# A change to a kernel

A Trainium2 kernel in raw Bass. Each change is traced through the code before it is run; then its result is given, and at the end why.

## The inputs

From the reference program:

~~~python
kernel_name = 'mk_lm_tower_d2_tok_ids768_r4_9e1ddc'
~~~

The reference program's inputs, by name, type and shape:

~~~text
x: int32 [8, 256]
L0_tok_quantum_params: float32 [8000, 3, 6, 2]
L0_tok_post_w: float32 [192, 6]
L0_tok_post_b: float32 [192]
L0_attn_wqkv_r: float32 [48, 144]
L0_attn_wqkv_i: float32 [48, 144]
L0_attn_wqkv_j: float32 [48, 144]
L0_attn_wqkv_k: float32 [48, 144]
L0_attn_wp_r: float32 [48, 48]
L0_attn_wp_i: float32 [48, 48]
L0_attn_wp_j: float32 [48, 48]
L0_attn_wp_k: float32 [48, 48]
L0_attn_bp: float32 [192]
L0_ffn_fc1_w: float32 [768, 192]
L0_ffn_fc1_b: float32 [768]
L0_ffn_fc2_w: float32 [192, 768]
L0_ffn_fc2_b: float32 [192]
L0_ffn_gate_pair: float32 [6, 2, 192]
L0_ffn_atom_in_w: float32 [5, 768, 192]
L0_ffn_atom_in_b: float32 [5, 768]
L0_ffn_atom_out_w: float32 [5, 192, 768]
L0_ffn_atom_out_b: float32 [5, 192]
L0_ffn_balance_bias: float32 [6, 2]
L1_ffn_router_w: float32 [192, 8]
L1_ffn_w_gate: float32 [8, 192, 192]
L1_ffn_w_up: float32 [8, 192, 192]
L1_ffn_w_down: float32 [8, 192, 192]
L1_ffn_ws_gate: float32 [192, 768]
L1_ffn_ws_up: float32 [192, 768]
L1_ffn_ws_down: float32 [768, 192]
L1_ffn_sg_w: float32 [192, 1]
L1_ffn_sg_b: float32 [1]
~~~

## The kernel

This version passes the check below. Parts that the changes do not touch are left out, as marked.

~~~python
import math
from contextlib import ExitStack
import numpy as np
import concourse.bass as bass
from concourse import mybir
from concourse.alu_op_type import AluOpType as ALU
F32 = mybir.dt.float32
F32R = mybir.dt.float32r
I32 = mybir.dt.int32
ACT = mybir.ActivationFunctionType
AX = mybir.AxisListType
P = 128
B, SEQ, D = 8, 256, 192
TPB = SEQ // P
NT = B * TPB
DA, DB = P, D - P
NQ, NL = 6, 3
NANG = NL * 2 * NQ
# ... lines 19 to 27 left out
def angle(layer, rz, q0=0, n=NQ):
    at = (2 * layer + rz) * NQ + q0
    return slice(at, at + n)
class Chain:
    def __init__(self, eng, sem):
        self.eng, self.sem, self.n = eng, sem, 0
# ... lines 34 to 50 left out
def statistics_on_vector(eng, link, sem, buf, stage):
# ... lines 52 to 55 left out
    link(eng.scalar_tensor_tensor(nmr[:, :], mv[:, :, 0], -1.0, rstd[:, :], ALU.mult, ALU.mult))
# ... lines 57 to 65 left out
def circuit_on_vector(eng, link, sem, buf):
    v = eng
    T16 = NT
    theta, red, sn, cs = buf["theta"], buf["red"], buf["sn"], buf["cs"]
    R, ZM, XP, W, U, M = buf["R"], buf["ZM"], buf["XP"], buf["W"], buf["U"], buf["M"]
    E, PP, TZ, G, OZ, OX, evp = buf["E"], buf["PP"], buf["TZ"], buf["G"], buf["OZ"], buf["OX"], buf["evp"]
    def mul(o, a, b):
        link(v.tensor_tensor(o, a, b, ALU.mult))
    def add(o, a, b):
        link(v.tensor_tensor(o, a, b, ALU.add))
    def neg(o, a):
        link(v.tensor_scalar(o, a, -1.0, None, ALU.mult))
    def wide(a, shape):
        return a.broadcast_to(shape)
    link(v.memset(W[:, :, :, :], 0.0))
    link(v.memset(evp[:, :, :], 0.0))
    link(v.memset(evp[:, :, NQ:NQ + 1], 1.0))
    v_theta = theta[:, :, :]
    v.wait_ge(sem["theta_in"], 16 * NT)
    link(v.tensor_scalar(red[:, 1, :, :].rearrange("p c t -> p t c"), v_theta, 1.0 / TWO_PI, ROUND, ALU.mult, ALU.add))
    link(v.tensor_scalar(red[:, 1, :, :], red[:, 1, :, :], -ROUND, None, ALU.add))
    link(v.scalar_tensor_tensor(red[:, 0, :, :].rearrange("p c t -> p t c"), red[:, 1, :, :].rearrange("p c t -> p t c"),
                                -TWO_PI_HI, v_theta, ALU.mult, ALU.add))
    link(v.scalar_tensor_tensor(red[:, 0, :, :], red[:, 1, :, :], -TWO_PI_LO, red[:, 0, :, :], ALU.mult, ALU.add))
    link(v.tensor_scalar(red[:, 0, :, :], red[:, 0, :, :], PI_SAFE, -PI_SAFE, ALU.min, ALU.max))
    link(v.scalar_tensor_tensor(red[:, 1, :, :], red[:, 0, :, :], -1.0, red[:, 0, :, :], ALU.mult, ALU.min))
    v.tensor_scalar(red[:, 1, :, :], red[:, 1, :, :], math.pi / 2, None, ALU.add).then_inc(sem["angles_ready"], 1)
    v.wait_ge(sem["trig_ready"], 2)
    mul(R[:, 0, :, :], sn[:, angle(0, 0), :], cs[:, angle(0, 1), :])
    mul(R[:, 1, :, :], sn[:, angle(0, 0), :], sn[:, angle(0, 1), :])
    link(v.tensor_copy(R[:, 2, :, :], cs[:, angle(0, 0), :]))
    neg(R[:, 3, :, :], R[:, 1, :, :])
    neg(R[:, 4, :, :], R[:, 0, :, :])
    rX, rY, rZ, nrY, nrX = (R[:, i, :, :] for i in range(5))
    link(v.tensor_copy(ZM[:, 0, :, :], cs[:, angle(1, 0), :]))
    neg(ZM[:, 1, :, :], sn[:, angle(1, 0), :])
    neg(ZM[:, 2, :, :], sn[:, angle(1, 0), :])
    link(v.tensor_copy(ZM[:, 3, :, :], cs[:, angle(1, 0), :]))
    zZ, zX = ZM[:, 0, :, :], ZM[:, 1, :, :]
# ... lines 105 to 112 stand in the diff
    mul(TZ[:, 0, :], TZ[:, 1, :], rZ[:, 3, :])
    mul(W[:, 1, 8:0:-2, :], zX[:, 1:5, :], rX[:, 2:6, :])
    link(v.tensor_copy(W[:, 3, 8:0:-2, :], zZ[:, 1:5, :]))
    mul(G[:, 0:4, :], zZ[:, 1:5, :], rZ[:, 2:6, :])
    mul(W[:, 0, 9:1:-2, :], G[:, 0:4, :], TZ[:, :, :])
    mul(G[:, 0:4, :], zX[:, 1:5, :], nrY[:, 2:6, :])
    mul(W[:, 2, 9:1:-2, :], G[:, 0:4, :], TZ[:, :, :])
    link(v.tensor_copy(W[:, 1, 0, :], zX[:, 4, :]))
    mul(W[:, 3, 0, :], zZ[:, 4, :], rX[:, 5, :])
    mul(W[:, 0, 1, :], zZ[:, 4, :], rY[:, 5, :])
    mul(W[:, 2, 1, :], zX[:, 4, :], rZ[:, 5, :])
    mul(W[:, 1:3, 10, :], XP[:, 0:2, 1, :], wide(rX[:, 2, :].unsqueeze(1), [P, 2, T16]))
    link(v.tensor_copy(W[:, 3, 10, :], xZ[:, 1, :]))
    mul(W[:, 0, 11, :], xZ[:, 1, :], rZ[:, 2, :])
    mul(W[:, 1, 11, :], xY[:, 1, :], rY[:, 2, :])
    mul(W[:, 2, 11, :], xX[:, 1, :], nrY[:, 2, :])
    def contract(q, n):
        mul(M[:, 0:2, 0:n, :], W[:, 1::-1, 0:n, :], wide(rX[:, q, :].unsqueeze(1).unsqueeze(1), [P, 2, n, T16]))
        add(U[:, 3:0:-2, 0:n, :], W[:, 0:2, 0:n, :], M[:, 0:2, 0:n, :])
        mul(M[:, 0:2, 0:n, :], W[:, 2:4, 0:n, :], wide(R[:, 1:3, q, :].unsqueeze(2), [P, 2, n, T16]))
        mul(M[:, 2:4, 0:n, :], W[:, 2:4, 0:n, :], wide(R[:, 2:4, q, :].unsqueeze(2), [P, 2, n, T16]))
        add(U[:, 0:3:2, 0:n, :], M[:, 0:4:2, 0:n, :], M[:, 1:4:2, 0:n, :])
    for q in (3, 2, 1):
        n = 4 + 2 * (3 - q)
        contract(q + 1, n)
        mul(W[:, :, 0:n, :], U[:, :, 0:n, :], wide(ZM[:, :, q, :].unsqueeze(2), [P, 4, n, T16]))
    contract(1, 12)
    mul(M[:, 0:2, :, :], U[:, 0:4:3, :, :], wide(rZ[:, 0, :].unsqueeze(1).unsqueeze(1), [P, 2, 12, T16]))
    add(E[:, 0:2, :, :], U[:, 3::-3, :, :], M[:, 0:2, :, :])
    mul(M[:, 0:2, :, :], U[:, 1:3, :, :], wide(R[:, 0:2, 0, :].unsqueeze(2), [P, 2, 12, T16]))
    add(E[:, 2, :, :], M[:, 0, :, :], M[:, 1, :, :])
    mul(M[:, 0:2, :, :], U[:, 1:3, :, :], wide(R[:, 1:5:3, 0, :].unsqueeze(2), [P, 2, 12, T16]))
    add(E[:, 3, :, :], M[:, 0, :, :], M[:, 1, :, :])
    E_I, E_Z, E_X, E_Y = (E[:, i, :, :] for i in range(4))
    X4, Y4, I4, Z4, P1, T1 = 0, 1, 2, 3, 10, 11
    def dot(o, pairs, g=0):
        for n, (a, b) in enumerate(pairs):
            mul(o if n == 0 else G[:, g, :], a, b)
            if n:
                add(o, o, G[:, g, :])
    mul(G[:, 0:4, :], E_X[:, 8:0:-2, :], wide(zX[:, 0, :].unsqueeze(1), [P, 4, T16]))
    mul(G[:, 4:8, :], E_Z[:, 9:1:-2, :], wide(zZ[:, 0, :].unsqueeze(1), [P, 4, T16]))
    add(OZ[:, 1:5, :], G[:, 0:4, :], G[:, 4:8, :])
    dot(OZ[:, 0, :], [(zZ[:, 5, :], E_I[:, Z4, :]), (zX[:, 5, :], E_X[:, X4, :])])
    dot(G[:, 1, :], [(zX[:, 0, :], E_X[:, Z4, :]), (zZ[:, 0, :], E_Z[:, I4, :])])
    mul(G[:, 2, :], zX[:, 0, :], E_I[:, X4, :])
# ... lines 159 to 164 stand in the diff
    link(v.memset(PP[:, 2, 3, :], 0.0))
    pA, pB, pD = G[:, 8:12, :], G[:, 12:16, :], G[:, 16:20, :]
    pC = PP[:, 0, :, :]
    t0, t1 = G[:, 0:4, :], G[:, 4:8, :]
    vI, vX, vY, vZ = (G[:, 20 + 4 * i:24 + 4 * i, :] for i in range(4))
    mul(pA, PP[:, 0, :, :], rX[:, 2:6, :])
    mul(t0, PP[:, 1, :, :], rY[:, 2:6, :])
    mul(t1, PP[:, 2, :, :], rZ[:, 2:6, :])
    add(pB, t0, t1)
    mul(t0, PP[:, 1, :, :], rZ[:, 2:6, :])
    mul(t1, PP[:, 2, :, :], nrY[:, 2:6, :])
    add(pD, t0, t1)
    mul(vI, xZ[:, 1:5, :], pB)
    mul(vZ, xZ[:, 1:5, :], pA)
    mul(t0, xX[:, 1:5, :], pC)
    mul(t1, nxY[:, 1:5, :], pD)
    add(vX, t0, t1)
    mul(t0, xY[:, 1:5, :], pC)
    mul(t1, xX[:, 1:5, :], pD)
    add(vY, t0, t1)
    mul(t0, vX, rX[:, 1:5, :])
    add(pA, vI, t0)
    mul(t0, vY, rY[:, 1:5, :])
    mul(t1, vZ, rZ[:, 1:5, :])
    add(pB, t0, t1)
    CZ = G[:, 36:40, :]
    link(v.tensor_copy(CZ[:, 0, :], rZ[:, 0, :]))
    for q in (1, 2, 3):
        mul(CZ[:, q, :], CZ[:, q - 1, :], rZ[:, q, :])
    mul(t0[:, 0:3, :], pB[:, 0:3, :], CZ[:, 0:3, :])
    add(OX[:, 1:4, :], pA[:, 0:3, :], t0[:, 0:3, :])
    s = [G[:, 40 + i, :] for i in range(8)]
    mul(s[0], pA[:, 3, :], rX[:, 1, :])
    mul(s[0], s[0], rX[:, 0, :])
    mul(s[1], rZ[:, 3, :], rZ[:, 2, :])
    mul(s[1], s[1], pB[:, 3, :])
    mul(s[1], s[1], nrY[:, 1, :])
    mul(s[1], s[1], rY[:, 0, :])
    add(OX[:, 4, :], s[0], s[1])
    mul(s[0], xY[:, 4, :], rY[:, 5, :])
    mul(s[0], s[0], rX[:, 4, :])
    mul(s[1], xZ[:, 4, :], rZ[:, 5, :])
    add(s[0], s[0], s[1])
    mul(s[1], xX[:, 4, :], nrY[:, 5, :])
    mul(s[1], s[1], rY[:, 4, :])
# ... lines 210 to 250 stand in the diff
HG = 4
SROW = 3 * 32 + HD
BIAS_ROWS = 2
VBLK = 32
QSIGN = [[1, -1, -1, -1], [1, 1, -1, 1], [1, 1, 1, -1], [1, -1, 1, 1]]
VSIGN = [[1, 1, 1, 1], [1, -1, 1, -1], [1, -1, -1, 1], [1, 1, -1, -1]]
LSIGN = [[1, 1, 1, 1], [-1, 1, -1, 1], [-1, 1, 1, -1], [-1, -1, 1, 1]]
NQKV = 2 * NU * P + D
NMAX, NEXP = 3, 2
BANK_MAX, BANK_EXP, BANK_AV, BANK_MISC = 0, NMAX, NMAX + NEXP, 6
VSLOT = 4
LEAD_X, LEAD_U, LEAD_V = -12, -11, -6
LAG_MAX, LAG_EXP, LAG_AV = 8, 10, 11
LAG_PAIR, LAG_OT, LAG_PROJ = 13, 20, 22
STEPS = range(LEAD_X, NH * (B - 1) + LAG_PROJ + 1)
def head_at(s, lag):
    n = s - lag
    return (n // NH, n % NH) if 0 <= n < NH * B else None
def misc_items(s):
    items = []
    if (s - LAG_MAX) % NH == 0 and 0 <= (s - LAG_MAX) // NH < B:
        items.append(("max", (s - LAG_MAX) // NH))
# ... lines 273 to 292 left out
def attention_on_tensor(nc, eng, sem, buf, ps):
    use = misc_uses()
    W, xa, xb = buf["wqkv"], buf["xa"], buf["xb"]
    QK, VS, PT, OTs, ident = buf["QK"], buf["VS"], buf["PT"], buf["OTs"], buf["ident"]
    def do_misc(item):
# ... lines 298 to 301 left out
        if kind == "x":
            eng.wait_ge(sem["xn_ready"], b + 1)
# ... lines 304 to 307 left out
        elif kind == "u":
            u = item[2]
            if u == 0:
                eng.wait_ge(sem["xs_half"], b + 1)
# ... lines 312 to 326 left out
        elif kind == "max":
            eng.wait_ge(sem["mx_done"], 4 * NH * (b + 1))
            for t in range(TPB):
                ins = eng.transpose(misc[0:NC * NH, P * t:P * t + P], buf["mx"][:, b % 2, t, :], ident[:, :])
# ... lines 331 to 336 left out
        elif kind == "proj":
            eng.wait_ge(sem["ot_half"], b + 1)
# ... lines 339 to 344 left out
        ins.then_inc(sem["misc_full"], 1)
    def scores_for_max(b, h, k):
# ... lines 347 to 350 left out
        for c in (2 * cp, 2 * cp + 1):
            ins = eng.matmul(ps[:, BANK_MAX + n % NMAX, SEQ * (c % 2):SEQ * (c % 2) + SEQ],
                             QK[0:SROW, b % 2, c, h, P * t:P * t + P], QK[0:SROW, b % 2, NC, h, :],
                             start=True, stop=True)
        ins.then_inc(sem["p1_full"], 1)
    def scores_for_exp(b, h, k):
# ... lines 357 to 360 left out
        eng.matmul(ps[:, BANK_EXP + n % NEXP, :], QK[0:SROW + BIAS_ROWS, b % 2, NC, h, P * t:P * t + P],
                   QK[0:SROW + BIAS_ROWS, b % 2, 2 * cp:2 * cp + 2, h, :], start=True, stop=True).then_inc(sem["p2_full"], 1)
    def values(b, h):
        n = NH * b + h
        if h == 0:
            eng.wait_ge(sem["vs_half"], b + 1)
# ... lines 367 to 370 left out
        for t in range(TPB):
            for c in range(NC):
# ... lines 373 to 377 left out
    eng.wait_ge(sem["vs_clear"], 1)
# ... lines 379 to 402 left out
def attention_on_scalar(nc, eng, sem, buf, ps):
    use = misc_uses()
    VS, PT, OTs, HL = buf["VS"], buf["PT"], buf["OTs"], buf["HL"]
    def do_misc(item):
        n, kind, b = use[item], item[0], item[1]
        misc = ps[:, BANK_MISC + n % 2, :]
        if kind in ("x", "u", "v", "ot"):
            eng.wait_ge(sem["misc_full"], n + 1)
        if kind == "x":
            if b:
                eng.wait_ge(sem["misc_full"], use[("v", b - 1)] + 1)
            eng.activation(buf["xa"][:, 0, :], misc[:, 0:SEQ], ACT.Copy).then_inc(sem["hi_ready"], 1)
            eng.activation(buf["xb"][0:DB, :], misc[0:DB, SEQ:2 * SEQ], ACT.Copy).then_inc(sem["hi_ready"], 1)
        elif kind == "u":
# ... lines 417 to 420 left out
            eng.activation(HL[:, b % 2, 0, u, :, :].rearrange("p g n -> p (g n)"), misc, ACT.Copy).then_inc(sem["hi_ready"], 1)
        elif kind == "v":
            if b >= VSLOT:
                eng.wait_ge(sem["av_full"], NH * (b - VSLOT + 1))
            for t in range(TPB):
                src = misc[:, D * t:D * t + D].rearrange("p (h a e) -> p h a e", h=NH, e=QD)
                eng.activation(VS[:, b % VSLOT, t, :, :, 0:QD], src, ACT.Copy)\
                   .then_inc(sem["vs_half"] if t == 0 else sem[f"misc_free{n % 2}"], 1)
        elif kind == "ot":
            eng.activation(buf["ot"][:, 0:SEQ], misc[:, 0:SEQ], ACT.Copy).then_inc(sem["ot_half"], 1)
# ... lines 431 to 440 left out
    def copy_out(b, h):
        n = NH * b + h
        eng.wait_ge(sem["av_full"], n + 1)
        if n >= 4:
            m = n - 4
            eng.wait_ge(sem["misc_full"], use[("pair", m // NH, m % NH // 2)] + 1)
# ... lines 447 to 463 left out
def attention_on_vector(nc, eng, link, sem, buf, ps):
# ... lines 465 to 467 left out
    def hi(n=1):
        hi_seen[0] += n
        eng.wait_ge(sem["hi_ready"], hi_seen[0])
    def normalize(b):
        if b >= 2:
            eng.wait_ge(sem["misc_full"], use[("x", b - 2)] + 1)
        for t in range(TPB):
            k = TPB * b + t
            ins = eng.tensor_scalar(buf["xn"][:, b % 2, t, :], H[:, k, :], buf["rstd"][:, k:k + 1], buf["nmr"][:, k:k + 1],
                                    ALU.mult, ALU.add)
            if t < TPB - 1:
                link(ins)
            else:
                ins.then_inc(sem["xn_ready"], 1)
    def do_misc(item):
        n, kind, b = use[item], item[0], item[1]
        misc, free = ps[:, BANK_MISC + n % 2, :], sem[f"misc_free{n % 2}"]
        if kind == "x":
            hi(2)
            eng.tensor_tensor(buf["xa"][:, 1, :], misc[:, 0:SEQ], buf["xa"][:, 0, :].bitcast(F32), ALU.subtract).then_inc(sem["xs_half"], 1)
            eng.tensor_tensor(buf["xb"][DB:P, :], misc[0:DB, SEQ:2 * SEQ], buf["xb"][0:DB, :].bitcast(F32),
                              ALU.subtract).then_inc(free, 1)
        elif kind == "u":
# ... lines 491 to 493 left out
            eng.tensor_tensor(halves[1], misc, halves[0].bitcast(F32), ALU.subtract).then_inc(free, 1)
        elif kind == "pair":
            k = item[2]
            eng.wait_ge(sem["misc_full"], n + 1)
            G = misc.rearrange("p (g e) -> p g e", e=8)
            link(eng.reciprocal(buf["rec"][:, :], G[:, 0:64:NC, QD]))
            link(eng.tensor_tensor(buf["rs"][:, :, :, :], buf["rec"][:, :].rearrange("p (k c) -> p k c", c=NC).unsqueeze(3).broadcast_to([P, 4, NC, NC]),
                                   buf["vsign"][:, :, :].unsqueeze(1).broadcast_to([P, 4, NC, NC]), ALU.mult))
            TM = buf["TM"]
            eng.tensor_tensor(TM[:, :, :, :, :].rearrange("p c k a e -> p k c a e"),
                              G[:, :, 0:QD].rearrange("p (k c a) e -> p k c a e", c=NC, a=NC),
                              buf["rs"][:, :, :, :].unsqueeze(4).broadcast_to([P, 4, NC, NC, QD]), ALU.mult).then_inc(free, 1)
            wait_misc_done(eng, sem, n)
            T0, T1, T2, T3 = (TM[:, c, :, :, :] for c in range(NC))
            f = lambda a: a.rearrange("p k (x y) e -> p (k x) y e", y=2)
            link(eng.tensor_tensor(f(T0), f(T0), f(T1)[:, :, ::-1, :], ALU.add))
            g = lambda a: a.rearrange("p k (x y) e -> p k x (y e)", y=2)
            link(eng.tensor_tensor(g(T0), g(T0), g(T2)[:, :, ::-1, :], ALU.add))
            if b and k == 0:
                eng.wait_ge(sem["misc_full"], use[("ot", b - 1)] + 1)
            dst = buf["o"][:, :, 2 * HD * k:2 * HD * k + 2 * HD].rearrange("p t (h a e) -> p h t a e", h=2, a=NC)
# ... lines 515 to 517 left out
        elif kind == "max":
            eng.wait_ge(sem["misc_full"], n + 1)
            if b:
                eng.wait_ge(sem["nm_in"], 32 * b)
            M = NC * NH
            eng.tensor_scalar(buf["nm"][0:M, 0, :], misc[0:M, 0:SEQ], -1.0, None, ALU.mult).then_inc(sem["nm_ready"], 1)
            eng.wait_ge(sem["nm_ready"], b + 1)
            eng.scalar_tensor_tensor(buf["nm"][0:M, 1, :], misc[0:M, 0:SEQ], -1.0, buf["nm"][0:M, 0, :].bitcast(F32),
                                     ALU.mult, ALU.subtract).then_inc(free, 1)
        elif kind == "proj":
            eng.wait_ge(sem["misc_full"], n + 1)
# ... lines 529 to 533 left out
    def maximum(b, h, k):
        t, cp = k // 2, k % 2
        n = 4 * (NH * b + h) + k
        if b >= 2 and h == 0 and k == 0:
            eng.wait_ge(sem["misc_full"], use[("max", b - 2)] + 1)
        eng.wait_ge(sem["p1_full"], n + 1)
        eng.reduce_max(buf["mx"][:, b % 2, t, :].rearrange("p (c h) -> p c h", h=NH)[:, 2 * cp:2 * cp + 2, h],
                       ps[:, BANK_MAX + n % NMAX, :].rearrange("p (c n) -> p c n", c=2), AX.X).then_inc(sem["mx_done"], 1)
    normalize(0)
    for s in STEPS:
        m = head_at(s, 0)
        items = misc_items(s)
        if m:
            for k in range(3):
                maximum(*m, k)
        for item in items[:1]:
            do_misc(item)
        if m:
            maximum(*m, 3)
        for item in items[1:]:
            do_misc(item)
        if (s - LEAD_X) % NH == NH - 2 and (s - LEAD_X) // NH + 1 < B:
            normalize((s - LEAD_X) // NH + 1)
# ... lines 557 to 563 stand in the diff
            eng.wait_ge(sem["nm_ready"], b + 1)
            wait_misc_done(eng, sem, use[("max", b)])
            if b >= 2:
                eng.wait_ge(sem["p2_full"], 4 * NH * (b - 1))
            for k in range(2):
                eng.dma_start(QK[SROW + k:SROW + k + 1, b % 2, 0:NC, :, :].bitcast(F32),
                              nm[0:NC * NH, k, :].bitcast(F32)).then_inc(sem["nm_in"], 16)
# ... lines 571 to 576 stand in the diff
                eng.wait_ge(sem["p2_full"], 4 * (NH * (b - 2) + 2 * j + 2))
            for blk, parts in ((0, [(0, 0, NU)]), (1, [(1, 0, NC), (0, NC, NU)]), (2, [(0, 0, NC), (1, NC, NU)]), (3, [(1, 0, NU)])):
                for half, u0, u1 in parts:
                    eng.dma_start(QK[32 * blk:32 * blk + HD, b % 2, u0:u1, 2 * j:2 * j + 2, :].rearrange("r u g n -> r u (g n)").bitcast(F32),
                                  HL[32 * j:32 * j + HD, b % 2, half, u0:u1, :, :].rearrange("r u g n -> r u (g n)").bitcast(F32)).then_inc(sem[f"qk_in{b % 2}{j}"], 16)
GT = 4
NG = NT // GT
GW = GT * P
SPLIT = (True, False, True)
HI_BASE = (0, 2 * NG, 3 * NG)
def transposed_on_vector(eng, link, sem, buf, ps, k):
    H, xn = buf["H"], buf[f"xn{k}"]
    for t in range(NT):
        eng.tensor_scalar(xn[:, t, :], H[:, t, :], buf["rstd"][:, t:t + 1], buf["nmr"][:, t:t + 1],
                          ALU.mult, ALU.add).then_inc(sem["xt_xn"], 1)
    if SPLIT[k]:
        xa, xb = buf[f"xa{k}"], buf[f"xb{k}"]
        for g in range(NG):
            cols, bank = slice(GW * g, GW * g + GW), 2 * (g % 2)
            eng.wait_ge(sem["xt_hi"], HI_BASE[k] + 2 * (g + 1))
            eng.tensor_tensor(xa[:, 1, cols], ps[:, bank, :], xa[:, 0, cols].bitcast(F32), ALU.subtract).then_inc(sem["xt_lo"], 1)
            eng.tensor_tensor(xb[DB:P, cols], ps[0:DB, bank + 1, :], xb[0:DB, cols].bitcast(F32), ALU.subtract).then_inc(sem["xt_free"], 1)
def transposed_on_tensor(eng, sem, buf, ps, k):
    for g in range(NG):
        n, bank = NG * k + g, 2 * (g % 2)
        eng.wait_ge(sem["xt_xn"], NT * k + GT * (g + 1))
# ... lines 603 to 635 left out
def ffn0_on_sync(eng, sem, buf, io):
    eng.wait_ge(sem["misc_full"], misc_uses()[("v", B - 1)] + 1)
# ... lines 638 to 659 left out
def ffn0_on_gpsimd(eng, link, sem, buf):
# ... lines 661 to 663 left out
    eng.tensor_tensor(W[:, 1:4:2, :], wf[:, :, :], W[:, 0:4:2, :].bitcast(F32), ALU.subtract).then_inc(sem["w1_ready"], 1)
# ... lines 665 to 669 left out
    for t in range(0, NT, 2):
        eng.wait_ge(sem["xt_xn"], t + 2)
        tiles = buf["H"][:, t:t + 2, :]
        eng.tensor_tensor(tiles, tiles, buf["b2"][:, :].unsqueeze(1).broadcast_to([P, 2, D]), ALU.add).then_inc(sem["b2_added"], 1)
# ... lines 674 to 761 left out
def ffn0_on_vector(eng, link, sem, buf, ps):
# ... lines 763 to 769 left out
    link(eng.tensor_tensor(gq[C, 0:2, :], gp[C, :, :], xc[C, :].unsqueeze(1).broadcast_to([NCT, 2, D]), ALU.mult))
    link(eng.tensor_tensor(gq[C, 2:4, :], gp[C, :, :], gp[C, :, :], ALU.mult))
    link(eng.tensor_tensor(gq[C, 4, :], xc[C, :], xc[C, :], ALU.mult))
# ... lines 773 to 776 left out
    link(eng.tensor_tensor(gl[C, :], gs[C, 0:2], gs[C, 2:4], ALU.mult))
    link(eng.scalar_tensor_tensor(gl[C, :], gl[C, :], gs[C, 4:5], buf["bal"][C, :], ALU.mult, ALU.add))
    link(eng.tensor_tensor(gr[C, 0:1], gl[C, 0:1], gl[C, 1:2], ALU.max))
    eng.tensor_scalar(gl[C, :], gl[C, :], gr[C, 0:1], None, ALU.subtract).then_inc(sem["gate_shift"], 1)
# ... lines 781 to 783 left out
    link(eng.tensor_scalar(ge[C, :], ge[C, :], gr[C, 0:1], None, ALU.mult))
    link(eng.tensor_tensor(gr[C, 1:2], ge[C, 0:1], ge[C, 1:2], ALU.is_ge))
    link(eng.tensor_tensor(gr[C, 2:3], ge[C, 0:1], ge[C, 1:2], ALU.max))
    link(eng.tensor_tensor(gr[C, 0:1], gr[C, 1:2], gr[C, 2:3], ALU.mult))
    link(eng.tensor_tensor(gr[C, 1:2], gr[C, 2:3], gr[C, 0:1], ALU.subtract))
# ... lines 789 to 804 left out
    link(eng.scalar_tensor_tensor(buf["hc"][C, :], cand[C, 0, :], gr[C, 0:1], buf["hc"][C, :], ALU.mult, ALU.add))
    eng.scalar_tensor_tensor(buf["hc"][C, :], cand[C, 1, :], gr[C, 1:2], buf["hc"][C, :], ALU.mult, ALU.add).then_inc(sem["cls_done"], 1)
# ... lines 807 to 816 left out
        for t, (at, w) in enumerate(((0, P), (P, 2 * P))):
# ... lines 818 to 845 left out
        for t, (at, w) in enumerate(((0, P), (P, 2 * P))):
# ... lines 847 to 852 left out
def attn1_on_vector(eng, link, sem, buf, ps):
    eng.wait_ge(sem["h2_in"], 16 * B)
    moments(eng, link, buf, range(0, NT, TPB))
# ... lines 856 to 858 left out
    def mask(b):
# ... lines 860 to 862 left out
        eng.scalar_tensor_tensor(buf["sc1"][:, b % 2, :], ps[:, 4 + b % 2, 0:SCW], float(D) ** -0.5, buf["mask"][:, :],
                                 ALU.mult, ALU.add).then_inc(sem["a1_masked"], 1)
# ... lines 865 to 867 left out
        eng.tensor_scalar(buf["m1"][:, b % 2, :], buf["m1"][:, b % 2, :], -1.0, None, ALU.mult).then_inc(sem["a1_shift"], 1)
    mask(0)
    for b in range(B):
# ... lines 871 to 877 left out
        for t in range(TPB):
            h = buf["H"][:, TPB * b + t, :]
            eng.scalar_tensor_tensor(h, ps[:, 7, D * t:D * t + D], buf["rec1"][:, t:t + 1], h, ALU.mult, ALU.add).then_inc(sem["a1_add"], 1)
# ... lines 881 to 886 left out
RW = NE + 2
# ... lines 888 to 891 left out
def ffn1_on_sync(eng, sem, buf, io):
    eng.wait_ge(sem["f0_add"], NT)
# ... lines 894 to 901 left out
def ffn1_on_gpsimd(eng, link, sem, buf, io):
    eng.wait_ge(sem["f0_add"], NT)
# ... lines 904 to 909 left out
        eng.affine_select(out=tile, in_=tile, compare_op=ALU.is_ge, fill=-1e9, base=0, pattern=[[-1, P]],
                          channel_multiplier=1).then_inc(sem["mask_ready"], 1)
# ... lines 912 to 914 left out
    eng.tensor_tensor(buf["wr"][:, 1:4:2, :], buf["wrf"][:, :, :], buf["wr"][:, 0:4:2, :].bitcast(F32), ALU.subtract).then_inc(sem["wr_ready"], 1)
    for n in range(NWC):
# ... lines 917 to 919 left out
        eng.tensor_tensor(W[:, 1:4:2, cols], wf, W[:, 0:4:2, cols].bitcast(F32), ALU.subtract).then_inc(sem["wgu_ready"], 1)
    for n in range(NG * MA):
# ... lines 922 to 927 left out
        eng.tensor_tensor(buf["hid1"][:, n % NHID, :], buf["prod"][:, n % 2, :], gb, ALU.mult).then_inc(sem["f1_hid"], 1)
# ... lines 929 to 932 left out
def ffn1_on_tensor(eng, sem, buf, ps):
# ... lines 934 to 951 left out
    def router_logits():
        eng.wait_ge(sem["router_lt"], NG)
        for t in range(NT):
            ins = eng.transpose(ps[:, 4, RW * t:RW * t + RW], buf["lt"][0:RW, P * t:P * t + P], ident[0:RW, 0:RW])
        ins.then_inc(sem["router_psum"], 1)
    def gates():
        eng.wait_ge(sem["gates_ready"], 1)
        for t in range(NT):
# ... lines 960 to 1030 left out
def ffn1_on_vector(eng, link, sem, buf, ps):
# ... lines 1032 to 1036 left out
    R = ps[:, 4, 0:NT * RW].rearrange("p (t r) -> p t r", r=RW)
    link(eng.reduce_max(mx[:, :], R[:, :, 0:NE], AX.X))
    link(eng.tensor_tensor(rl[:, :, 0:NE], R[:, :, 0:NE], mx[:, :].unsqueeze(2).broadcast_to([P, NT, NE]), ALU.subtract))
    eng.tensor_scalar(rl[:, :, NE], R[:, :, NE], buf["sgb"][:, 0:1], -1.0, ALU.add, ALU.mult).then_inc(sem["router_shift"], 1)
# ... lines 1041 to 1043 left out
    for e in range(NE):
        q = rl[:, :, e:e + 1].broadcast_to([P, NT, NE])
        link(eng.tensor_tensor(cmp[:, :, e, :], rl[:, :, 0:NE], q, ALU.is_gt))
    for e in range(1, NE):
        q = rl[:, :, e:e + 1].broadcast_to([P, NT, e])
# ... lines 1049 to 1051 left out
    link(eng.tensor_tensor(rk[:, :, :], rk[:, :, :], rl[:, :, 0:NE], ALU.mult))
    link(eng.reduce_sum(mx[:, :], rk[:, :, :], AX.X))
    link(eng.reciprocal(mx[:, :], mx[:, :]))
    link(eng.tensor_scalar(buf["oma"][:, :], ga[:, :, NE], -1.0, 1.0, ALU.mult, ALU.add))
    link(eng.tensor_tensor(mx[:, :], mx[:, :], buf["oma"][:, :], ALU.mult))
    eng.tensor_tensor(ga[:, :, 0:NE], rk[:, :, :], mx[:, :].unsqueeze(2).broadcast_to([P, NT, NE]), ALU.mult).then_inc(sem["gates_ready"], 1)
    def product(n):
        eng.wait_ge(sem["f1_up"], n + 1)
        eng.wait_ge(sem["f1_silu"], n + 1)
        if n >= 2:
            eng.wait_ge(sem["f1_hid"], n - 1)
        eng.tensor_tensor(buf["prod"][:, n % 2, :], ps[:, 2 + n % 2, :], buf["sg"][:, n % 2, :], ALU.mult).then_inc(sem["f1_prod"], 1)
    for k in range(NG):
        eng.wait_ge(sem["gt_hi"], k + 1)
        rows, cols = slice(0, NGATE), slice(GW * k, GW * k + GW)
        eng.tensor_tensor(buf["gt"][LOROW:LOROW + NGATE, cols], ps[rows, 6 + k % 2, :], buf["gt"][rows, cols].bitcast(F32),
                          ALU.subtract).then_inc(sem["gt_done"], 1)
    for n in range(NG * MA + DOWN_LAG):
        if n < NG * MA:
            product(n)
        if (n + 1 - DOWN_LAG) % MA == 0 and n >= MA:
            g = (n + 1 - DOWN_LAG) // MA - 1
            eng.wait_ge(sem["f1_used"], MA * (g + 1))
# ... lines 1075 to 1084 stand in the diff
        "mh_zero", "xct_ones", "xct_psum", "xct_ready", "atom_full", "atom_act", "cand_full", "cls_done", "h2_in",
        "gate_sq", "gate_root", "gate_shift", "gate_exp", "f0_full", "f0_act", "f0_out", "f0_add",
        "mask_zero", "mask_ready", "a1_scores", "a1_masked", "a1_shift", "a1_exp", "a1_pt_psum", "a1_pt", "a1_av", "a1_add",
# ... lines 1088 to 1093 stand in the diff
    eng.wait_ge(sem["ev_ready"], 1)
    for c in range(4):
        eng.transpose(ps[:, 0, P * c:P * c + P], buf["evp"][:, 4 * c:4 * c + 4, :].rearrange("p t e -> p (t e)"),
                      ident[:, :]).then_inc(sem["evt_psum"], 1)
    eng.wait_ge(sem["pw_in"], 64)
    for c in range(4):
        eng.wait_ge(sem["evt_ready"], c + 1)
        for k in range(2):
            if c >= 2:
                eng.wait_ge(sem["h_ready"], 2 * c + k - 3)
            eng.matmul(ps[:, 1 + (2 * c + k) % 4, 0:2 * D], evt[:, c, :],
                       pw[:, 2 * k:2 * k + 2, :].rearrange("p t d -> p (t d)"), start=True, stop=True).then_inc(sem["emb_psum"], 1)
def embedding_on_scalar(eng, sem, buf, ps):
    eng.wait_ge(sem["angles_ready"], 1)
    eng.activation(buf["sn"][:, :, :], buf["red"][:, 0, :, :], ACT.Sin).then_inc(sem["trig_ready"], 1)
    eng.activation(buf["cs"][:, :, :], buf["red"][:, 1, :, :], ACT.Sin).then_inc(sem["trig_ready"], 1)
    for c in range(4):
        eng.wait_ge(sem["evt_psum"], 4)
        eng.activation(buf["evt"][:, c, :], ps[:, 0, P * c:P * c + P], ACT.Copy).then_inc(sem["evt_ready"], 1)
    for i in range(8):
        eng.wait_ge(sem["emb_psum"], i + 1)
        eng.activation(buf["H"][:, 2 * i:2 * i + 2, :].rearrange("p t d -> p (t d)"), ps[:, 1 + i % 4, 0:2 * D],
                       ACT.Copy).then_inc(sem["h_ready"], 1)
def program(nc, io, out):
    ctx = ExitStack()
    with ctx:
        def alloc(scope, buf, name, shape, dt=F32):
            buf[name] = scope.enter_context(nc.sbuf_tensor(name, shape, dt))
        sem = {n: ctx.enter_context(nc.semaphore(n)) for n in SEMS}
        buf = {}
        for name, shape, dt in (("H", [P, NT, D], F32), ("ident", [P, P], F32), ("st", [P, NT, 6], F32),
                                ("mv", [P, NT, 2], F32), ("rstd", [P, NT], F32), ("nmr", [P, NT], F32),
                                ):
            alloc(ctx, buf, name, shape, dt)
        first = ctx.enter_context(ExitStack())
        for name, shape, dt in (("QK", [P, 2, NU, NH, SEQ], F32R), ("VS", [P, VSLOT, TPB, NH, NC, VBLK // NC], F32),
                                ("wqkv", [P, 4, NQKV], F32R), ("wp", [P, 2, D], F32), ("wps", [P, 2, D], F32),
                                ("bp", [P, D], F32), ("vsign", [P, NC, NC], F32)):
            alloc(first, buf, name, shape, dt)
        with ExitStack() as scope:
            for name, shape in (("theta", [P, NT, NANG]), ("red", [P, 2, NANG, NT]), ("sn", [P, NANG, NT]),
# ... lines 1135 to 1141 stand in the diff
            alloc(scope, buf, "ids", [P, NT], I32)
        with ExitStack() as scope:
            for name, shape, dt in (("HL", [P, 2, 2, NU, 2, SEQ], F32R), ("PT", [P, 2, TPB, NC, SEQ], F32),
                                    ("OTs", [P, 4, SEQ], F32), ("o", [P, TPB, D], F32), ("ot", [P, 2 * SEQ], F32),
                                    ("TM", [P, NC, 4, NC, QD], F32), ("rec", [P, 16], F32), ("rs", [P, 4, NC, NC], F32),
                                    ("nm", [P, 2, SEQ], F32R), ("mx", [P, 2, TPB, NC * NH], F32),
                                    ("xn", [P, 2, TPB, D], F32), ("xa", [P, 2, SEQ], F32R), ("xb", [P, SEQ], F32R)):
                alloc(scope, buf, name, shape, dt)
        first.close()
        with ExitStack() as scope:
            for place, size, group in (
                    ("first operand stack", NU * NH * SEQ,
                     (("ain", [P, NA, 2, HF], F32), ("b1", [P, MF], F32), ("b2", [P, D], F32), ("bal", [P, 2], F32),
                      ("gp", [P, 2, D], F32), ("aob", [P, 2, D], F32))),
                    ("second operand stack and values", NU * NH * SEQ + VSLOT * TPB * NH * VBLK,
                     (("aout", [P, NA, MF, D], F32), ("hid0", [P, 2, MF, GW], F32))),
                    ("weights", 4 * NQKV, (("w1f", [P, 2, HF], F32), ("w1", [P, 4, HF], F32R), ("w2", [P, MF, D], F32))),
                    ("the others", None,
                     (("xn0", [P, NT, D], F32), ("xa0", [P, 2, NT * P], F32R), ("xb0", [P, NT * P], F32R), ("hc", [P, D], F32),
                      ("xc", [P, D], F32), ("xct", [P, 2, NCT], F32), ("mh", [P, NA, MF, NCT], F32), ("gq", [P, 5, D], F32),
                      ("gs", [P, 5], F32), ("gl", [P, 2], F32), ("ge", [P, 2], F32), ("gr", [P, 3], F32), ("cand", [P, 2, D], F32)))):
                for name, shape, dt in group:
                    alloc(scope, buf, name, shape, dt)
                if size:
                    rest = size - sum(math.prod(shape[1:]) for _, shape, _ in group)
                    alloc(scope, buf, "behind " + place, [P, rest])
        for name, shape, dt in (("wgu", [P, 4, 2 * HALL], F32R), ("wd", [P, MA, D], F32), ("sel", [P, MR + 1, P], F32R),
                                ("wgf", [P, 2, 2, WC], F32), ("wrf", [P, 2, RW], F32), ("wr", [P, 4, RW], F32R),
                                ("sgb", [P, 1], F32), ("mask", [P, SCW], F32), ("gt", [P, NT * P], F32R)):
            alloc(ctx, buf, name, shape, dt)
        with ExitStack() as scope:
            for name, shape, dt in (("xn1", [P, NT, D], F32), ("xtA", [P, NT * P], F32), ("xtB", [DB, NT * P], F32),
                                    ("sc1", [P, 2, SCW], F32), ("p1", [P, 2, SCW], F32), ("pt1", [P, 2, SCW], F32),
                                    ("m1", [P, 2, TPB], F32), ("sum1", [P, 2, TPB], F32), ("rec1", [P, TPB], F32)):
                alloc(scope, buf, name, shape, dt)
        with ExitStack() as scope:
            for name, shape, dt in (("xn2", [P, NT, D], F32), ("hid1", [P, NHID, GW], F32), ("xa2", [P, 2, NT * P], F32R),
                                    ("xb2", [P, NT * P], F32R), ("sgp", [P, 2, 2, GW], F32), ("gb", [P, 2, GW], F32),
                                    ("gbs", [P, GW], F32), ("rl", [P, NT, NGATE], F32), ("ga", [P, NT, NGATE], F32),
                                    ("rmx", [P, NT], F32), ("oma", [P, NT], F32), ("rk", [P, NT, NE], F32),
                                    ("cmp", [P, NT, NE, NE], F32)):
                alloc(scope, buf, name, shape, dt)
# ... lines 1184 to 1188 left out
        def _(eng):
            eng.dma_start(buf["ids"][:, :], io["ids"]).then_inc(sem["ids_in"], 16)
# ... lines 1191 to 1199 left out
            eng.wait_ge(sem["pw_zero"], 1)
            for j in range(4):
                eng.dma_start(buf["pw"][EVW * j:EVW * j + NQ + 1, j, :], io["post"]).then_inc(sem["pw_in"], 16)
            attention_on_sync(nc, eng, sem, buf)
            ffn0_on_sync(eng, sem, buf, io)
            ffn1_on_sync(eng, sem, buf, io)
            eng.wait_ge(sem["f1_add"], NT)
            eng.dma_start(out.rearrange("a (h p) d -> p (a h) d", p=P), buf["H"][:, :, :]).then_inc(sem["out_sent"], 16)
            eng.wait_ge(sem["out_sent"], 16)
        @block.gpsimd
        def _(eng):
            link = Chain(eng, sem["pool_step"])
            eng.memset(buf["pw"][:, :, :], 0.0).then_inc(sem["pw_zero"], 1)
            eng.memset(buf["ident"][:, :], 0.0).then_inc(sem["ident_zero"], 1)
            eng.wait_ge(sem["ids_in"], 16)
            for t in range(NT):
                eng.indirect_dma_start(buf["theta"][:, t, :], None, io["qp"],
                                       bass.IndirectOffsetOnAxis(ap=buf["ids"][:, t:t + 1], axis=0)).then_inc(sem["theta_in"], 16)
            eng.wait_ge(sem["ident_zero"], 1)
            eng.affine_select(out=buf["ident"][:, :], in_=buf["ident"][:, :], compare_op=ALU.not_equal, fill=1.0, base=0,
                              pattern=[[-1, P]], channel_multiplier=1).then_inc(sem["ident_ready"], 1)
            W, wf = buf["wqkv"], buf["wf"]
            eng.wait_ge(sem["wqkv_in"], 96)
            link(eng.tensor_tensor(wf[:, :, :], wf[:, :, :], buf["wsg"][:, :, :], ALU.mult))
            link(eng.tensor_copy(W[:, 0:4:2, :], wf[:, :, :]))
            eng.tensor_tensor(W[:, 1:4:2, :], wf[:, :, :], W[:, 0:4:2, :].bitcast(F32), ALU.subtract).then_inc(sem["wqkv_ready"], 1)
# ... lines 1226 to 1235 stand in the diff
               .then_inc(sem["vs_clear"], 1)
            eng.wait_ge(sem["bp_in"], 16)
            for b in range(B):
                eng.wait_ge(sem["xn_ready"], b + 1)
                tiles = buf["H"][:, TPB * b:TPB * b + TPB, :]
                eng.tensor_tensor(tiles, tiles, buf["bp"][:, :].unsqueeze(1).broadcast_to([P, TPB, D]), ALU.add).then_inc(sem["bp_added"], 1)
            ffn0_on_gpsimd(eng, link, sem, buf)
            ffn1_on_gpsimd(eng, link, sem, buf, io)
        @block.scalar
        def _(eng):
            embedding_on_scalar(eng, sem, buf, ps)
            root_on_scalar(eng, sem, buf, 0)
            eng.wait_ge(sem["vs_clear"], 1)
            attention_on_scalar(nc, eng, sem, buf, ps)
            root_on_scalar(eng, sem, buf, 1)
            ffn0_on_scalar(eng, sem, buf, ps)
            root_on_scalar(eng, sem, buf, 2)
            attn1_on_scalar(eng, sem, buf, ps)
            root_on_scalar(eng, sem, buf, 3)
            ffn1_on_scalar(eng, sem, buf, ps)
# ... lines 1256 to 1261 stand in the diff
            statistics_on_vector(eng, link, sem, buf, 0)
            eng.wait_ge(sem["vsign_in"], 16)
            attention_on_vector(nc, eng, link, sem, buf, ps)
            ffn0_on_vector(eng, link, sem, buf, ps)
            attn1_on_vector(eng, link, sem, buf, ps)
            eng.wait_ge(sem["a1_add"], NT)
            ffn1_on_vector(eng, link, sem, buf, ps)
        @block.tensor
        def _(eng):
            embedding_on_tensor(eng, sem, buf, ps)
            eng.wait_ge(sem["h_ready"], 8)
            attention_on_tensor(nc, eng, sem, buf, ps)
            ffn0_on_tensor(eng, sem, buf, ps)
            attn1_on_tensor(eng, sem, buf, ps)
            ffn1_on_tensor(eng, sem, buf, ps)
def quaternion_layout(parts):
    return np.concatenate([np.concatenate([parts[r ^ c] for c in range(NC)], 1) for r in range(NC)], 0)
def arrange(inputs):
    a = {}
    get = lambda n: np.asarray(inputs[n])
    a["ids"] = get("x").reshape(NT, P).T
    a["qp"] = get("L0_tok_quantum_params").transpose(0, 1, 3, 2).reshape(VOCAB, NANG)
    a["post"] = np.concatenate([get("L0_tok_post_w").T, get("L0_tok_post_b")[None]], 0)
    full = quaternion_layout([get(f"L0_attn_wqkv_{c}") for c in "rijk"])
    sign = np.repeat(np.repeat(np.array(LSIGN, np.float32), D // NC, 0), 3 * D // NC, 1)
    w = np.zeros((D, NQKV), np.float32)
    s = np.zeros((D, NQKV), np.float32)
    for u in range(NU):
        for h in range(NH):
            for comp in range(NC):
                src = (0 if u < NC else D) + h * HD + ((u ^ comp) if u < NC else comp) * QD
                dst = (2 * u + h % 2) * P + 32 * (h // 2) + comp * QD
                w[:, dst:dst + QD] = full[:, src:src + QD]
                s[:, dst:dst + QD] = sign[:, src:src + QD] * (QSIGN[u][comp] if u < NC else 1)
# ... lines 1296 to 1299 left out
    a["wp_sign"] = np.repeat(np.repeat(np.array(LSIGN, np.float32), D // NC, 0), D // NC, 1)
# ... lines 1301 to 1323 left out
def kernel(**inputs):
# ... lines 1325 to 1329 left out
    io = {n: nc.dram_tensor("in_" + n, a.shape, _mybir.dt.from_np(a.dtype), kind="ExternalInput").ap() for n, a in arrays.items()}
# ... lines 1331 to 1334 left out
~~~

## The check

Each version is built for the chip and then run in the instruction-level simulator with its race detector on. The run must end, and the outputs must be finite and agree with the reference within bounds. A version can fail by a data race, a semaphore race, a deadlock, NaN or inf, wrong values, a read of memory that it has not written, or a refusal by the build. The simulator fills memory that was never written with NaN and refuses most reads of bytes that still belong to an earlier tile. The race detector takes semaphore waits and drains, with what follows from them, as order. Queue order serves between TensorE's matmuls and transposes, except in the row-tile case below; on another engine it does not order a compute instruction's write after an earlier compute instruction's read, whatever the distance. It also counts as data races, when nothing orders them, two engines on one PSUM bank and 32-partition quadrant, reads included; two matmuls from different row tiles of one tiling mode into one bank and quadrant; and two Pool instructions in which different Q7 cores both read or both write the same 16 partitions, the cores being counted from each operand's start partition. A wait on an engine's compute instruction covers its earlier compute instructions. Most reads of SBUF or PSUM bytes last written under another tensor's name are refused, padding included.

## Change 1, to the kernel above

~~~diff
--- before.py
+++ after.py
@@ -105,8 +105,9 @@
     mul(XP[:, 0, :, :], cs[:, angle(1, 1), :], cs[:, angle(1, 0), :])
     neg(XP[:, 1, :, :], sn[:, angle(1, 1), :])
     mul(XP[:, 2, :, :], cs[:, angle(1, 1), :], sn[:, angle(1, 0), :])
-    link(v.tensor_copy(XP[:, 3, :, :], sn[:, angle(1, 1), :]))
     xX, xY, xZ, nxY = (XP[:, i, :, :] for i in range(4))
+    v.tensor_copy(XP[:, 3, :, :], sn[:, angle(1, 1), :]).then_inc(sem["planes_ready"], 1)
+    v.wait_ge(sem["planes_ready"], 1)
     link(v.memset(TZ[:, 3, :], 1.0))
     link(v.tensor_copy(TZ[:, 2, :], rZ[:, 5, :]))
     mul(TZ[:, 1, :], TZ[:, 2, :], rZ[:, 4, :])
@@ -159,6 +160,54 @@
     mul(G[:, 3, :], zZ[:, 0, :], E_Y[:, Y4, :])
     link(v.tensor_tensor(G[:, 2, :], G[:, 2, :], G[:, 3, :], ALU.subtract))
     dot(OZ[:, 5, :], [(zZ[:, 5, :], G[:, 1, :]), (zX[:, 5, :], G[:, 2, :])])
+    s = [G[:, 40 + i, :] for i in range(8)]
+    zeta, zeta5 = s[2], s[3]
+    mul(zeta, rZ[:, 4, :], rZ[:, 3, :])
+    mul(zeta5, zeta, rZ[:, 5, :])
+    dot(s[4], [(xY[:, 0, :], E_Y[:, T1, :]), (xZ[:, 0, :], E_Z[:, T1, :])])
+    dot(OX[:, 0, :], [(xX[:, 0, :], E_X[:, P1, :]), (zeta5, s[4])])
+    dot(s[4], [(xY[:, 0, :], E_Y[:, P1, :]), (xZ[:, 0, :], E_Z[:, P1, :])])
+    mul(s[5], xX[:, 0, :], zeta5)
+    mul(s[5], s[5], E_X[:, T1, :])
+    add(s[4], s[4], s[5])
+    mul(OX[:, 5, :], xZ[:, 5, :], s[4])
+    mul(s[5], zeta, rY[:, 5, :])
+    mul(s[4], s[5], E_I[:, T1, :])
+    mul(s[4], s[4], xY[:, 5, :])
+    mul(s[6], rX[:, 5, :], E_I[:, P1, :])
+    mul(s[6], s[6], xX[:, 5, :])
+    add(s[4], s[4], s[6])
+    mul(s[4], s[4], xX[:, 0, :])
+    add(OX[:, 5, :], OX[:, 5, :], s[4])
+    mul(s[4], xY[:, 0, :], E_Z[:, P1, :])
+    mul(s[6], xZ[:, 0, :], E_Y[:, P1, :])
+    link(v.tensor_tensor(s[4], s[4], s[6], ALU.subtract))
+    mul(s[4], s[4], nxY[:, 5, :])
+    mul(s[4], s[4], rX[:, 5, :])
+    add(OX[:, 5, :], OX[:, 5, :], s[4])
+    mul(s[4], xY[:, 0, :], E_Z[:, T1, :])
+    mul(s[6], xZ[:, 0, :], E_Y[:, T1, :])
+    link(v.tensor_tensor(s[4], s[4], s[6], ALU.subtract))
+    mul(s[4], s[4], xX[:, 5, :])
+    mul(s[4], s[4], s[5])
+    add(OX[:, 5, :], OX[:, 5, :], s[4])
+    mul(OZ[:, :, :], OZ[:, :, :], cs[:, angle(2, 0), :])
+    v.wait_ge(sem["strings_ready"], 1)
+    mul(OX[:, :, :], OX[:, :, :], sn[:, angle(2, 0), :])
+    v.tensor_tensor(evp[:, :, 0:NQ].rearrange("p t q -> p q t"), OZ[:, :, :], OX[:, :, :],
+                    ALU.subtract).then_inc(sem["ev_ready"], 1)
+def neighbour_strings_on_gpsimd(eng, link, sem, buf):
+    v, T16 = eng, NT
+    R, XP, PP, G, OX = (buf[n] for n in ("R", "XP", "PP", "GX", "OX"))
+    rX, rY, rZ, nrY, nrX = (R[:, i, :, :] for i in range(5))
+    xX, xY, xZ, nxY = (XP[:, i, :, :] for i in range(4))
+    def mul(o, a, b):
+        link(v.tensor_tensor(o, a, b, ALU.mult))
+    def add(o, a, b):
+        link(v.tensor_tensor(o, a, b, ALU.add))
+    def wide(a, shape):
+        return a.broadcast_to(shape)
+    v.wait_ge(sem["planes_ready"], 1)
     mul(PP[:, 0:2, 0:3, :], XP[:, 0:2, 2:5, :], wide(rX[:, 3:6, :].unsqueeze(1), [P, 2, 3, T16]))
     link(v.tensor_copy(PP[:, 2, 0:3, :], xZ[:, 2:5, :]))
     link(v.tensor_copy(PP[:, 0:2, 3, :], XP[:, 0:2, 5, :]))
@@ -210,41 +259,7 @@
     mul(s[1], s[1], CZ[:, 3, :])
     add(s[0], s[0], s[1])
     mul(s[0], s[0], xZ[:, 5, :])
-    add(OX[:, 4, :], OX[:, 4, :], s[0])
-    zeta, zeta5 = s[2], s[3]
-    mul(zeta, rZ[:, 4, :], rZ[:, 3, :])
-    mul(zeta5, zeta, rZ[:, 5, :])
-    dot(s[4], [(xY[:, 0, :], E_Y[:, T1, :]), (xZ[:, 0, :], E_Z[:, T1, :])])
-    dot(OX[:, 0, :], [(xX[:, 0, :], E_X[:, P1, :]), (zeta5, s[4])])
-    dot(s[4], [(xY[:, 0, :], E_Y[:, P1, :]), (xZ[:, 0, :], E_Z[:, P1, :])])
-    mul(s[5], xX[:, 0, :], zeta5)
-    mul(s[5], s[5], E_X[:, T1, :])
-    add(s[4], s[4], s[5])
-    mul(OX[:, 5, :], xZ[:, 5, :], s[4])
-    mul(s[5], zeta, rY[:, 5, :])
-    mul(s[4], s[5], E_I[:, T1, :])
-    mul(s[4], s[4], xY[:, 5, :])
-    mul(s[6], rX[:, 5, :], E_I[:, P1, :])
-    mul(s[6], s[6], xX[:, 5, :])
-    add(s[4], s[4], s[6])
-    mul(s[4], s[4], xX[:, 0, :])
-    add(OX[:, 5, :], OX[:, 5, :], s[4])
-    mul(s[4], xY[:, 0, :], E_Z[:, P1, :])
-    mul(s[6], xZ[:, 0, :], E_Y[:, P1, :])
-    link(v.tensor_tensor(s[4], s[4], s[6], ALU.subtract))
-    mul(s[4], s[4], nxY[:, 5, :])
-    mul(s[4], s[4], rX[:, 5, :])
-    add(OX[:, 5, :], OX[:, 5, :], s[4])
-    mul(s[4], xY[:, 0, :], E_Z[:, T1, :])
-    mul(s[6], xZ[:, 0, :], E_Y[:, T1, :])
-    link(v.tensor_tensor(s[4], s[4], s[6], ALU.subtract))
-    mul(s[4], s[4], xX[:, 5, :])
-    mul(s[4], s[4], s[5])
-    add(OX[:, 5, :], OX[:, 5, :], s[4])
-    mul(OZ[:, :, :], OZ[:, :, :], cs[:, angle(2, 0), :])
-    mul(OX[:, :, :], OX[:, :, :], sn[:, angle(2, 0), :])
-    v.tensor_tensor(evp[:, :, 0:NQ].rearrange("p t q -> p q t"), OZ[:, :, :], OX[:, :, :],
-                    ALU.subtract).then_inc(sem["ev_ready"], 1)
+    v.tensor_tensor(OX[:, 4, :], OX[:, 4, :], s[0], ALU.add).then_inc(sem["strings_ready"], 1)
 NH, HD, NC = 8, 24, 4
 QD = HD // NC
 NU = NC + 1
@@ -557,7 +572,6 @@
 def attention_on_sync(nc, eng, sem, buf):
     use = misc_uses()
     QK, HL, nm = buf["QK"], buf["HL"], buf["nm"]
-    eng.wait_ge(sem["qk_clear"], 2)
     for s in STEPS:
         if ("max", (s - LAG_MAX) // NH) in misc_items(s):
             b = (s - LAG_MAX) // NH
@@ -571,6 +585,8 @@
         n = s - LAG_EXP + 2 * NH - 1
         b, j = n // NH, n % NH // 2
         if n % 2 == 0 and 0 <= b < B:
+            if b < 2:
+                eng.wait_ge(sem[f"qk_clear{b}"], 1)
             wait_misc_done(eng, sem, use[("u", b, NU - 1)])
             wait_misc_done(eng, sem, use[("u", b, NU - 2)])
             if b >= 2:
@@ -1075,10 +1091,10 @@
             for t in range(0, GT, 2):
                 h = buf["H"][:, GT * g + t:GT * g + t + 2, :]
                 eng.tensor_tensor(h, ps[:, 6 + t // 2, 0:2 * D].rearrange("p (t d) -> p t d", t=2), h, ALU.add).then_inc(sem["f1_add"], 2)
-SEMS = ["ids_in", "theta_in", "angles_ready", "trig_ready", "ev_ready", "ident_zero", "ident_ready", "pw_zero", "pw_in",
+SEMS = ["ids_in", "theta_in", "angles_ready", "trig_ready", "planes_ready", "strings_ready", "ev_ready", "ident_zero", "ident_ready", "pw_zero", "pw_in",
         "evt_psum", "evt_ready", "emb_psum", "h_ready", "dve_step", "pool_step", "out_sent",
         "var_ready", "std_ready", "wqkv_in", "wqkv_ready", "wp_in", "wp_ready", "bp_in", "bp_added", "vsign_in",
-        "vs_clear", "qk_clear", "xn_ready", "misc_full", "misc_free0", "misc_free1", "qk_in00", "qk_in01", "qk_in02", "qk_in03", "qk_in10", "qk_in11", "qk_in12", "qk_in13", "hi_ready", "xs_half", "vs_half", "ot_half",
+        "vs_clear", "qk_clear0", "qk_clear1", "xn_ready", "misc_full", "misc_free0", "misc_free1", "qk_in00", "qk_in01", "qk_in02", "qk_in03", "qk_in10", "qk_in11", "qk_in12", "qk_in13", "hi_ready", "xs_half", "vs_half", "ot_half",
         "p1_full", "mx_done", "nm_ready", "nm_in", "p2_full", "exp_done", "av_full", "av_out", "o_ready",
         "xt_xn", "xt_full", "xt_hi", "xt_lo", "xt_free",
         "w1_in", "w1_ready", "b1_in", "w2_in", "b2_in", "b2_added", "gate_in", "aob_in", "ain_in", "aout_in", "hc_in", "xc_in",
@@ -1088,6 +1104,10 @@
         "wd_in", "sel_in", "sgb_in", "wr_in", "wr_ready", "wgu_in0", "wgu_in1", "wgu_ready", "gt_zero", "router_psum",
         "router_shift", "router_exp", "gates_ready", "gt_psum", "gt_hi", "gt_done", "f1_gate", "f1_up", "f1_silu",
         "f1_spread", "f1_gb", "f1_prod", "f1_hid", "f1_used", "router_t", "router_lt",  "f1_add"]
+def clear_operands(eng, link, sem, buf, slot):
+    link(eng.memset(buf["QK"][:, slot, :, :, :].rearrange("p u h n -> p (u h n)").bitcast(F32), 0.0))
+    eng.memset(buf["QK"][96:P, slot, NC, :, :].rearrange("p h n -> p (h n)").bitcast(F32), 1.0).then_inc(sem[f"qk_clear{slot}"], 1)
+    eng.wait_ge(sem[f"qk_clear{slot}"], 1)
 def embedding_on_tensor(eng, sem, buf, ps):
     evt, pw, ident = buf["evt"], buf["pw"], buf["ident"]
     eng.wait_ge(sem["ident_ready"], 1)
@@ -1135,7 +1155,7 @@
                                 ("cs", [P, NANG, NT]), ("R", [P, 5, NQ, NT]), ("ZM", [P, 4, NQ, NT]),
                                 ("XP", [P, 4, NQ, NT]), ("W", [P, 4, 12, NT]), ("U", [P, 4, 12, NT]),
                                 ("M", [P, 4, 12, NT]), ("E", [P, 4, 12, NT]), ("PP", [P, 3, 4, NT]),
-                                ("TZ", [P, 4, NT]), ("G", [P, 48, NT]), ("OZ", [P, NQ, NT]), ("OX", [P, NQ, NT]),
+                                ("TZ", [P, 4, NT]), ("G", [P, 48, NT]), ("GX", [P, 48, NT]), ("OZ", [P, NQ, NT]), ("OX", [P, NQ, NT]),
                                 ("evp", [P, NT, EVW]), ("evt", [P, 4, P]), ("pw", [P, 4, D]),
                                 ("wf", [P, 2, NQKV]), ("wsg", [P, 2, NQKV])):
                 alloc(scope, buf, name, shape)
@@ -1226,10 +1246,8 @@
             eng.wait_ge(sem["wp_in"], 64)
             link(eng.tensor_tensor(buf["wp"][:, 0, :], buf["wp"][:, 0, :], buf["wps"][:, 0, :], ALU.mult))
             eng.tensor_tensor(buf["wp"][0:DB, 1, :], buf["wp"][0:DB, 1, :], buf["wps"][0:DB, 1, :], ALU.mult).then_inc(sem["wp_ready"], 1)
-            for s in range(2):
-                link(eng.memset(buf["QK"][:, s, :, :, :].rearrange("p u h n -> p (u h n)").bitcast(F32), 0.0))
-                eng.memset(buf["QK"][96:P, s, NC, :, :].rearrange("p h n -> p (h n)").bitcast(F32), 1.0).then_inc(sem["qk_clear"], 1)
-                eng.wait_ge(sem["qk_clear"], s + 1)
+            neighbour_strings_on_gpsimd(eng, link, sem, buf)
+            clear_operands(eng, link, sem, buf, 1)
             VS = buf["VS"][:, :, :, :, :, :].rearrange("p s t h a e -> p (s t h a) e")
             link(eng.memset(VS, 0.0))
             eng.memset(VS[:, ::NC, QD:QD + 1], 1.0)\
@@ -1256,6 +1274,7 @@
         @block.vector
         def _(eng):
             link = Chain(eng, sem["dve_step"])
+            clear_operands(eng, link, sem, buf, 0)
             circuit_on_vector(eng, link, sem, buf)
             eng.wait_ge(sem["h_ready"], 8)
             moments(eng, link, buf, range(NT))
~~~

### Trace

**1. The diff, hunk by hunk.**
- Hunk 1: the copy into `XP[:, 3]` leaves the `link` chain, increments `planes_ready`, and Vector waits for it.
- Hunk 2: the E-based X observables move up on Vector, using `G[:, 40:48]`. A wait on `strings_ready` precedes the scaling of `OX`. The neighbour strings become a Pool function on `R`, `XP`, `PP`, `GX`, `OX`.
- Hunk 3: the old tail goes; the final add into `OX[:, 4]` increments `strings_ready`.
- Hunks 4 and 5: the sync wait `qk_clear >= 2` becomes `qk_clear{b}` >= 1 for b < 2, in the operand DMA branch.
- Hunk 6: names in `SEMS`.
- Hunk 7: `clear_operands(slot)`.
- Hunk 8: buffer `GX`, [128, 48, 16] fp32.
- Hunks 9 and 10: Pool runs the strings and clears slot 1; Vector clears slot 0 first.

**2. Inputs of the Pool function.** It opens with `v.wait_ge(sem["planes_ready"], 1)`. On Vector the increment sits on the last of the `R` and `XP` writes; earlier ones are linked, and a wait on an engine's compute instruction covers its earlier compute instructions. Does the Pool code need anything later? The printed body names `rX, rY, rZ, nrY, xX, xY, xZ, nxY, PP, G, OX, CZ, s`; no `E_*`, `TZ`, `sn`, `cs` or `OZ`. After the increment Vector only reads `R` and `XP`. Closed by that wait.

**3. Names and first writes in `GX` and `PP`.** Python `G` in the Pool function is `buf["GX"]`, rows 0 to 47. `t0` and `t1` hold 0:8, `pA, pB, pD` 8:20, `vI..vZ` 20:36, `CZ` 36:40, `s` 40:48. Each is a `mul`, `add` or copy output before it is read: `t0` and `t1` are written before `add(pB, t0, t1)`, `CZ[:, 0]` before q = 1, and `s[0]`, `s[1]` before the add. `PP[:, 0:2, 0:3]`, `PP[:, 2, 0:3]`, `PP[:, 0:2, 3]` and the memset of `PP[:, 2, 3]` fill all twelve rows. `T16`, `wide`, `mul`, `add` are defined locally; `dot` is not called there. No unwritten read.

**4. Pool legality and Q7 cores.** Operations are multiply, add, copy and memset, fp32, all SBUF. The widest is `[P, 2, 3, T16]` with a broadcast on the first free dimension; its inner 3 and 16 are contiguous. The Trainium skill's GPSIMD page warns that consecutive Pool instructions are no barrier between Q7 cores. Every operand starts at partition 0 and spans 128, so each core keeps its own 16 partitions, and every step but the last is linked. The last, unlinked, is followed by a memset of `QK`, which shares no bytes with it. Closed.

**5. `OX` written by two engines.** Does Vector's work collide with Pool's? Vector writes `OX[:, 0]` and `OX[:, 5]`; Pool writes `OX[:, 1:4]` and `OX[:, 4]`. The columns are disjoint. The whole-tensor access `mul(OX[:, :, :], ...)` comes after `v.wait_ge(sem["strings_ready"], 1)`, and that increment is on Pool's final write. All six columns exist by then. Closed by that wait.

**6. Moved Vector arithmetic.** `s` is now defined in the Vector function on `G`. `zeta`, `zeta5` are s[2], s[3]; s[4] to s[6] are temporaries, each written before use. `dot` uses `G[:, 0]` as scratch, while `G[:, 1:4]` was last needed by `OZ[:, 5]`, already linked. `E_Y`, `T1`, `P1` and `nxY` are in scope; the formulas are unchanged. The old code read nothing from the strings in these lines except through `OX`. Values hold.

**7. Cycle between engines.** Pool reaches the strings after `ids_in`, the theta DMAs, `wqkv_in >= 96` and `wp_in >= 64`. Vector needs `theta_in`, issued earlier by Pool, and `trig_ready` from Scalar, which needs `angles_ready` from Vector. Then `planes_ready` fires, Pool runs, `strings_ready` fires, and `ev_ready` follows. Could `wqkv_in` depend on `ev_ready`? Sync lines 1191 to 1199 are left out, but the printed sync wait after them needs only `pw_zero`, Pool's first instruction, and Pool waited for the same DMAs before. Nothing printed closes a cycle.

**8. `QK` clears and the DMA writes.** Operand DMAs run where n = s + 5 is even: b = 0 at s = -5, -3, -1, 1; b = 1 at s = 3, 5, 7, 9; b = 2 from s = 11. The first of each slot waits for `qk_clear0` or `qk_clear1`. Is the `nm` DMA, which lost its wait, still ordered? It runs for b = 0 at s = 8 and b = 1 at s = 16; sync has passed both waits by s = 3. b >= 2 uses slots already cleared. Closed by the new `if b < 2` wait at s = -5 and s = 3.

**9. Tensor reads of cleared rows.** TensorE reads rows 0:120 and the ones in 120:122 of unit NC. Slot 0 is now cleared by Vector. Vector waits `qk_clear0` before everything else, and thus before `xn_ready`, on which TensorE waits for kind "x" before any score. Slot 1's clear precedes `vs_clear` on Pool, which TensorE awaits. Both are ordered independently of left-out `qk_in` waits.

**10. `clear_operands` itself.** The first memset is linked, so the second at partitions 96 to 127 overwrites in order; on Pool this also separates cores counted from partition 96. One increment per semaphore, so no ambiguous wait. F32 views start at legal partitions; 10240 elements per partition fit the slot.

**11. Overlay with the attention scope.** The circuit scope grows by 3072 bytes, from 64448 to 67520; the attention scope holds 75584, so the peak does not move. Do moved offsets expose a reuse? Now `wsg` reaches up to `TM`, `rec`, `rs` and `nm`, and `ids` lies under `nm`. Pool read `wsg` before `wqkv_ready`; the `ids` reads ended with `theta_in`. Vector writes these tiles only after `misc_full` results from TensorE, which itself first waits `vs_clear`, later on Pool than those reads. `xn` starts at offset 69440, past the old scope. Pool's use of `GX`, `R`, `XP` ends at `strings_ready`, before `ev_ready`. Closed.

**12. Semaphores.** `qk_clear` disappears from the list; the printed users are all replaced. Three names net are added, well under 256 from the printed lists. Left-out lines could name the old semaphore, but nothing printed suggests it.

**13. Weighing.** No fault stood up. The riskiest new access is Vector's scaling of the whole `OX`, partly produced by Pool; `v.wait_ge(sem["strings_ready"], 1)` closes it. The `nm` DMA is next, closed by the program order of sync. The forecast is a pass.

Verdict before the run: it passes the check (chance of passing: 90 in 100).

### Result

The version passed the check.

## Why change 1 passed

A near version failed with a data race:

~~~text
RaceCondition: Serialization hazard (Pool instruction with Q7 core 0 writing SBUF partitions 96-111 then Pool instruction with Q7 core 6 writing SBUF partitions 96-111): the earlier instruction is Pool instruction #78 and engine Pool is only synchronized with Pool instructions through #77 when the current instruction issues; two Q7 cores both reading, or both writing, the same 16 SBUF partitions at the same time can corrupt data and hang the Pool engine (seen on trn2 hardware). Make the Pool engine wait for the earlier instruction's completion before it issues the current one.
Earlier instruction:
[cut]
~~~

From that version to this one:

~~~diff
--- before.py
+++ after.py
@@ -1108,4 +1108,5 @@
     link(eng.memset(buf["QK"][:, slot, :, :, :].rearrange("p u h n -> p (u h n)").bitcast(F32), 0.0))
     eng.memset(buf["QK"][96:P, slot, NC, :, :].rearrange("p h n -> p (h n)").bitcast(F32), 1.0).then_inc(sem[f"qk_clear{slot}"], 1)
+    eng.wait_ge(sem[f"qk_clear{slot}"], 1)
 def embedding_on_tensor(eng, sem, buf, ps):
     evt, pw, ident = buf["evt"], buf["pw"], buf["ident"]
~~~

The easiest place to break is the hand-over on Pool from `clear_operands(eng, link, sem, buf, 1)` to `link(eng.memset(VS, 0.0))`. The second memset in the helper starts at partition 96, so its Q7 core 0 writes partitions 96-111. The `VS` memset starts at partition 0, so its core 6 writes those same partitions. The tensors share no bytes; the two cores' simultaneous writes are the hazard.

The near version lacked only `eng.wait_ge(sem[f"qk_clear{slot}"], 1)`. Its message reports core 0, then core 6, on 96-111, with Pool synchronized only through #77. The instructions are not named, but of the Pool writes printed up to there only the ones memset (#78) starts at partition 96, and the `VS` memset is the next Pool instruction after it. The wait makes Pool hold the latter until the former completes. In the kernel before the change `eng.wait_ge(sem["qk_clear"], s + 1)` did this.

The rule on shared partitions is the checker's, repeated in the message; the Trainium skill's GPSIMD page adds that consecutive Pool instructions are no barrier between cores.

The rest holds through `planes_ready` before Pool reads `R` and `XP`, `strings_ready` before Vector scales all of `OX`, and the per-slot waits on sync.

On a chip. No chip run of this version is shown, and a pass in the simulator leaves that open.

The trace in hindsight. The forecast was right. Steps 2, 5 and 8 closed the new cross-engine orders correctly, and the byte totals of step 11 recount to 64448, 67520 and 75584. The trace missed the narrowest point, though: step 10 treated the link between the two memsets as what separates the cores and did not follow the second one to the `VS` memset, nor cite the helper's wait. Step 13 therefore ranked `OX` and `nm` as the riskiest. Step 4 checked shared bytes at the end of the strings, where both starts are partition 0. Steps 7 and 12 carried doubts over left-out lines, about a cycle and about old uses of `qk_clear`; the pass settles both for the simulator.

To carry over. When Pool memsets move into a helper, compare the start partitions of its instructions with those of the later Pool instructions, and find a wait or an explicit drain between them wherever different Q7 cores write the same 16 partitions, even in different tensors.
